# A change to a kernel

A Trainium2 kernel in Tile for eight cores. Each change is traced through the code before it is run; then its result is given, and at the end why.

## The inputs

From the reference program:

~~~python
kernel_name = 'mk_adj_resnorm_d4_adj_r2_60d617'
~~~

The reference program's inputs, by name, type and shape, before any split over the cores:

~~~text
x: bfloat16 [4096, 256]
adj: bfloat16 [4096, 4096]
L0_gnn_W1: bfloat16 [512, 256]
L0_gnn_b1: bfloat16 [256]
L0_gnn_W2: bfloat16 [512, 256]
L0_gnn_b2: bfloat16 [256]
L1_gnn_W: bfloat16 [8, 256, 32]
L1_gnn_b: bfloat16 [8, 32]
L2_gnn_W1: bfloat16 [128, 256]
L2_gnn_b1: bfloat16 [128]
L2_gnn_W2: bfloat16 [256, 128]
L2_gnn_b2: bfloat16 [256]
L3_gnn_W: bfloat16 [256, 256]
L3_gnn_b: bfloat16 [256]
~~~

## The kernel

This version passes the check below.

~~~python
import heapq
import concourse.bass as bass
from concourse import mybir
from concourse.libnrt import ArmIdentity, get_dma_mask_from_physical
from concourse.masks import make_identity
BF = mybir.dt.bfloat16
F32 = mybir.dt.float32
ACT = mybir.ActivationFunctionType
OP = mybir.AluOpType
R = 8
NT = 4
GROUP = [list(range(8))]
ARMS = 512
XW = 258
def input_shard_spec():
    return {"adj": (("core_a", "core_b", "hbm"), None)}
class Prog:
    def __init__(self):
        self.t = 0.0
        self.q = []
        self.n = 0
    def after(self, delay, fn):
        heapq.heappush(self.q, (self.t + delay, self.n, fn))
        self.n += 1
    def unit(self, dur, fn):
        while self.q and self.q[0][0] <= self.t + 1e-9:
            heapq.heappop(self.q)[2]()
        fn()
        self.t += dur
    def flush(self, upto=1e9):
        upto += self.t
        while self.q and self.q[0][0] <= upto:
            t, _, fn = heapq.heappop(self.q)
            self.t = max(self.t, t)
            fn()
def kernel(tc, ins, outs):
    nc = tc.nc
    out = outs[0]
    adj, x = ins["adj"], ins["x"]
    with (
        tc.sbuf_pool(name="res", bufs=1) as res,
        tc.sbuf_pool(name="tmp", bufs=5) as tmp,
        tc.psum_pool(name="agg", bufs=1) as aggp,
        tc.psum_pool(name="wps", bufs=2) as wpsp,
        tc.psum_pool(name="tps", bufs=2) as tpsp,
    ):
        def T(shape, dt, name, **kw):
            return res.tile(shape, dt, name=name, **kw)
        AT = [[T([128, 8, 256], BF, f"AT{h}_{c}") for c in range(4)] for h in range(2)]
        An = [T([128, 2, 1024], BF, f"An{h}") for h in range(2)]
        X = T([128, 32, XW], BF, "X", tag="X")
        xo = T([128, NT, 256], BF, "xo")
        W1 = T([128, 4, 256], BF, "W1")
        b1 = T([128, 256], BF, "b1")
        ident = T([128, 128], BF, "ident")
        ones = T([128, 128], BF, "ones")
        eps5 = T([128, 1], F32, "eps5")
        warm = T([128, 1], F32, "warm")
        FH = [T([128, R, XW], BF, f"FH{i}") for i in range(1, NT)]
        FH0 = [T([128, R, 128 + 2 * f], BF, f"FH0{f}") for f in range(2)]
        F1 = [T([128, R, 256], BF, f"F1{i}") for i in range(NT)]
        FU = [T([128, R, 128], BF, f"FU{i}") for i in range(NT)]
        F3 = [T([128, R, 256], BF, f"F3{i}") for i in range(1, NT)]
        F30 = [T([128, R, 128], BF, f"F30{f}") for f in range(2)]
        FO = [T([128, R, 256], BF, f"FO{i}") for i in range(NT)]
        bufs = FH0 + FH + F1 + FU + F30 + F3 + FO
        shared = {id(FH[1]): FH[2], id(F1[2]): F1[3]}
        slot, n_slots = {}, 0
        for b in bufs[:-NT]:
            slot[id(b)] = n_slots
            n_slots += id(b) not in shared
        fo_slot = [n_slots, n_slots, n_slots + 1, n_slots + 2, n_slots + 3]
        def blk(i, r, j):
            m = r * 4 + j
            return AT[i // 2][m // 8][:, m % 8, (i % 2) * 128:(i % 2 + 1) * 128]
        dr = T([128, NT, 2], F32, "dr")
        dg = T([128, NT, 2], F32, "dg")
        de = T([128, NT, 2], F32, "de")
        de2 = T([128, NT, 1], F32, "de2")
        sr = T([128, NT, 2], F32, "sr")
        zr = T([128, 256], BF, "zr")
        xr = T([128, 256], BF, "xr")
        sv = T([128, NT], F32, "sv")
        xT = [T([128, 2, 128], BF, f"xT{i}") for i in range(NT)]
        hT = [T([128, 2, 128], BF, f"hT{i}") for i in range(NT)]
        h = [T([128, XW], BF, f"h{i}") for i in range(NT)]
        xh = [T([128, 256], F32, f"xh{i}") for i in range(NT)]
        x1 = [T([128, 256], BF, f"x1{i}") for i in range(NT)]
        xb1 = [T([128, 256], F32, f"xb1{i}") for i in range(NT)]
        vbs = [T([128, 256], F32, f"vbs{i}") for i in range(NT)]
        ur = [T([128, 128], BF, f"ur{i}") for i in range(NT)]
        b1r = [T([128, 128], F32, f"b1r{i}") for i in range(NT)]
        z = [T([128, 256], F32, f"z{i}") for i in range(NT)]
        g3 = [T([128, 256], BF, f"g3{i}") for i in range(NT)]
        g30 = [T([128, 128], BF, f"g30{f}") for f in range(2)]
        xb3 = [T([128, 256], F32, f"xb3{i}") for i in range(NT)]
        W1T = T([128, 2, 128], BF, "W1T")
        W2T = T([128, 256], BF, "W2T")
        W3T = T([128, 2, 256], BF, "W3T")
        nb2 = T([128, 256], BF, "nb2")
        Wcc = T([128, 2, 256], BF, "Wcc")
        junk = T([128, 256], BF, "junk")
        vb2c = T([128, 256], F32, "vb2c")
        vb3c = T([128, 256], F32, "vb3c")
        bcc = T([128, 256], F32, "bcc")
        mm = nc.tensor.matmul
        V = nc.vector
        nc.vector.memset(b1[:], 0.0)
        nc.vector.memset(eps5[:], 1e-5)
        make_identity(nc, ident[:])
        nc.vector.memset(ones[:], 1.0)
        nc.vector.memset(X[:, :, 256:257], 1.0)
        with tc.manual_schedule():
            def rows(r0, n):
                return x[bass.ds(r0, n * 128), :].rearrange("(t p) f -> p t f", p=128)
            def ldx(eng, q):
                return eng.dma_start(out=X[:, q * 4:(q + 1) * 4, 0:256], in_=rows(q * 512, 4))
            def lda(hh, c, t0, t1):
                return nc.sync.dma_start(out=AT[hh][c][:, t0:t1], in_=adj[hh * 256:(hh + 1) * 256, c * 1024 + t0 * 128:c * 1024 + t1 * 128], transpose=True)
            def ldw(q):
                return nc.scalar.dma_start(out=W1[:, 2 * q:2 * q + 2], in_=ins["L0_gnn_W1"][q * 256:(q + 1) * 256, :].rearrange("(k p) f -> p k f", p=128))
            def behind(load, other):
                tc.add_manual_dep(load.ins, other.ins.name,
                                  mybir.DependencyInfo(mybir.DependencyClass.Sync, mybir.DependencyReason.DATA), reason="queue order")
            nc.scalar.dma_start(out=b1[0:1, :], in_=ins["L0_gnn_b1"].rearrange("(o f) -> o f", o=1))
            tr_ld, nat = [], []
            for hh in range(2):
                ldx(nc.sync, hh)
                nat.append(nc.sync.dma_start(out=An[hh][:], in_=adj[hh * 256:(hh + 1) * 256, 0:1024].rearrange("(a p) m -> p a m", p=128)))
            behind(nc.gpsimd.remote_dma_hostgen_rebase(), nat[0])
            for c in range(1, 4):
                for hh in range(2):
                    cuts = (0, 4, 8) if c == 3 else (0, 8)
                    for t0, t1 in zip(cuts, cuts[1:]):
                        tr_ld.append(lda(hh, c, t0, t1))
            behind(tr_ld[0], nat[0])
            pid = nc.scalar.partition_id()
            nc.scalar.dma_start(out=xo[:], in_=rows(pid * 512, 4))
            ldw(0)
            nc.scalar.activation(warm[:], eps5[:], ACT.Sqrt)
            cctx = tc.collective(replica_groups=GROUP, shared_outs=[b[:] for b in bufs], sems=n_slots + 4)
            cc = cctx.__enter__()
            held = []
            def bcast(buf, src, dst=None):
                sem = cc.sems[slot[id(buf)]]
                dst = buf[:] if dst is None else dst
                src = src if isinstance(src, bass.AP) else src[:]
                inc = cc.remote_dma_broadcast_einops(dst, src, remote_sem=sem, repeat="R p f -> S p R f")
                held.append((inc, dst))
                if id(buf) not in shared:
                    cc.wait_inc(sem, sum(n for n, _ in held), acquire=[d for _, d in held])
                    held.clear()
            P = Prog()
            def transp(dst, src_ap, nblk, copy=nc.scalar.copy):
                ps = tpsp.tile([128, nblk, 128], BF, name="tp", tag="tp")
                P.t += 0.066 * nblk
                for k in range(nblk):
                    nc.tensor.transpose(ps[:, k], src_ap[:, k * 128:(k + 1) * 128], ident[:])
                copy(dst, ps[:])
            def agg_ps(i):
                return aggp.tile([128, 512], F32, name=f"agg{i}")
            def evac(ps_ap, cols=256, parts=1):
                a = tmp.tile([128, cols], BF, name="ev", tag=f"ev{cols}")
                n = cols // parts
                for p in range(parts):
                    nc.scalar.copy(a[:, p * n:(p + 1) * n], ps_ap[:, p * n:(p + 1) * n])
                return a
            def wtile(dur=0.0):
                P.t += dur
                return wpsp.tile([128, 256], F32, name="w", tag="w")
            def moments(t):
                st = tmp.tile([128, 6], F32, name="st", tag="st")
                mv = tmp.tile([128, 2], F32, name="mv", tag="mv")
                V.bn_stats(st[:], t[:])
                V.bn_aggr(mv[:], st[:])
                return mv
            def rstd(var, scale=1.0, bias=None):
                sd = tmp.tile([128, 1], F32, name="sd", tag="sd")
                nc.scalar.activation(sd[:], var, ACT.Sqrt, scale=scale, bias=eps5[:] if bias is None else bias)
                V.reciprocal(sd[:], sd[:])
                return sd
            def std2(sd, q, sc, bi):
                nc.scalar.activation(sd[:, 0:1], q[:], ACT.Sqrt, scale=sc, bias=bi)
                nc.scalar.activation(sd[:, 1:2], q[:], ACT.Sqrt, bias=eps5[:])
            def variance(t):
                q = tmp.tile([128, 1], F32, name="q", tag="q")
                nc.scalar.activation(junk[:], t[:], ACT.Square, scale=1.0 / 16, accum_out=q[:])
                return q
            def norm(dst, t, mv, sd):
                V.tensor_scalar(dst, t[:], mv[:, 0:1], sd[:], op0=OP.subtract, op1=OP.mult)
            wu = tpsp.tile([128, 128], F32, name="wu", tag="tp")
            for _ in range(25):
                mm(wu[:], lhsT=ident[:], rhs=ident[:], start=True, stop=True)
            ps = [agg_ps(i) for i in range(2)]
            wpre = [wpsp.tile([128, 2, 256], F32, name="wpre", tag="w") for _ in range(2)]
            for i in range(NT):
                mm(wpre[i // 2][:, i % 2], lhsT=ones[:], rhs=b1[:], start=(i % 2 == 0), stop=False, skip_group_check=True)
            def l0a(i, c, rng=(0, 8)):
                for t in range(*rng):
                    mm(ps[i][:, 0:257], lhsT=AT[i // 2][c][:, t, (i % 2) * 128:(i % 2 + 1) * 128],
                       rhs=X[:, c * 8 + t, 0:257], start=(c == 0 and t == 0), stop=(c == 3 and t == 7))
            def pre0(i):
                for k in range(2):
                    mm(wpre[i // 2][:, i % 2], lhsT=xT[i][:, k], rhs=W1[:, k], start=False, stop=False, skip_group_check=True)
            def degs(pair):
                q = slice(pair[0], pair[0] + 2)
                for i in pair:
                    V.tensor_scalar_add(dg[:, i, 0:1], ps[i][:, 256:257], 1e-8)
                    V.tensor_scalar_add(dg[:, i, 1:2], ps[i][:, 256:257], 1.0)
                nz = tmp.tile([128, 2, 1], F32, name="nz", tag="nz")
                ez = tmp.tile([128, 2, 1], F32, name="ez", tag="ez")
                V.tensor_scalar(ez[:], dg[:, q, 1:2], 0.0, 1e30, op0=OP.is_equal, op1=OP.mult)
                V.tensor_scalar(nz[:], dg[:, q, 1:2], 0.0, None, op0=OP.not_equal)
                V.tensor_tensor(dg[:, q, 1:2], dg[:, q, 1:2], ez[:], op=OP.add)
                def root():
                    nc.scalar.activation(dr[:, q], dg[:, q], ACT.Sqrt)
                def fin():
                    V.reciprocal(dr[:, q], dr[:, q])
                    V.tensor_tensor(dr[:, q, 1:2], dr[:, q, 1:2], nz[:], op=OP.mult)
                    for i in pair:
                        V.tensor_copy(h[i][:, 256:257], dr[:, i, 1:2])
                return root, fin
            def tr0a(i, a, copy=nc.scalar.copy):
                aT = tmp.tile([128, 2, 128], BF, name="aT", tag="aT")
                transp(aT[:], a, 2, copy)
                return aT
            def m0a(i, aT):
                w = wpre[i // 2][:, i % 2]
                for k in range(2):
                    mm(w, lhsT=aT[:, k], rhs=W1[:, 2 + k], start=False, stop=(k == 1), skip_group_check=True)
            def h0a(i):
                w = wpre[i // 2][:, i % 2]
                if i:
                    V.tensor_scalar_max(h[i][:, 0:256], w, 0.0)
                    bcast(FH[i - 1], h[i])
                else:
                    V.tensor_scalar_max(h[0][:, 0:128], w[:, 0:128], 0.0)
                    bcast(FH0[0], h[0][:, 0:128])
                    V.tensor_scalar_max(h[0][:, 128:256], w[:, 128:256], 0.0)
            def dee(pair):
                q = slice(pair[0], pair[0] + 2)
                V.tensor_scalar(de[:, q], dg[:, q], 1e-5, None, op0=OP.mult)
                V.tensor_tensor(de2[:, q], de[:, q, 1:2], dg[:, q, 0:1], op=OP.mult)
                V.tensor_tensor(sr[:, q], dg[:, q], dr[:, q], op=OP.mult)
            def hx(i):
                transp(hT[i][:], h[i], 2)
                V.tensor_tensor(xh[i][:], xo[:, i], h[i][:, 0:256], op=OP.add)
            u = l0a
            for i in range(NT):
                V.memset(h[i][:, 257:258], 0.0)
            def c4(i, c):
                u(i, c, (0, 4))
                u(i + 1, c, (0, 4))
                u(i, c, (4, 8))
                u(i + 1, c, (4, 8))
            def xt(i):
                transp(xT[i][:], xo[:, i], 2, V.tensor_copy)
            def tp0(hh, g):
                if hh or g < 2:
                    pst = tpsp.tile([128, 2, 2, 128], BF, name="tp", tag="tp")
                else:
                    pst = aggp.tile([128, 2, 2, 256], BF, name=f"agg{g}")
                for t in range(2):
                    for a in range(2):
                        nc.tensor.transpose(pst[:, t, a, 0:128], An[hh][:, a, (2 * g + t) * 128:(2 * g + t + 1) * 128], ident[:])
                copy = V.tensor_copy if (g + hh) % 2 else nc.scalar.copy
                copy(AT[hh][0][:, 2 * g:2 * g + 2].rearrange("p t (a n) -> p t a n", a=2), pst[:, :, :, 0:128])
            def u2(i, g):
                u(i, 0, (2 * g, 2 * g + 2))
                u(i + 1, 0, (2 * g, 2 * g + 2))
            behind(ldx(nc.scalar, 2), nat[0])
            for g in range(4):
                tp0(0, g)
            behind(ldx(nc.gpsimd, 3), nat[1])
            for g in range(3):
                u2(0, g)
            tp0(1, 0)
            tp0(1, 1)
            u2(0, 3)
            ps += [agg_ps(i) for i in range(2, NT)]
            u2(2, 0)
            tp0(1, 2)
            u2(2, 1)
            tp0(1, 3)
            for q, t in ((4, 0), (5, 1), (6, 2), (7, 3)):
                behind(ldx(nc.scalar, q), tr_ld[t])
            behind(ldw(1), tr_ld[3])
            xt(0)
            u(2, 0, (4, 6))
            u(3, 0, (4, 6))
            xt(1)
            u(2, 0, (6, 8))
            u(3, 0, (6, 8))
            xt(2)
            pre0(0)
            xt(3)
            pre0(1)
            c4(0, 1)
            pre0(2)
            pre0(3)
            c4(2, 1)
            c4(0, 2)
            u(2, 2)
            u(3, 2)
            u(0, 3, (0, 4))
            u(1, 3, (0, 4))
            u(0, 3, (4, 8))
            a0 = evac(ps[0][:, 0:256])
            u(1, 3, (4, 8))
            a1 = evac(ps[1][:, 0:256])
            u(2, 3, (0, 1))
            aT0 = tr0a(0, a0, V.tensor_copy)
            u(2, 3, (1, 4))
            aT1 = tr0a(1, a1)
            m0a(0, aT0)
            h0a(0)
            root01, fin01 = degs((0, 1))
            u(2, 3, (4, 8))
            a2 = evac(ps[2][:, 0:256])
            root01()
            u(3, 3, (0, 3))
            m0a(1, aT1)
            fin01()
            bcast(FH0[1], h[0][:, 128:258])
            h0a(1)
            dee((0, 1))
            u(3, 3, (3, 6))
            aT2 = tr0a(2, a2)
            u(3, 3, (6, 8))
            a3 = evac(ps[3][:, 0:256])
            root23, fin23 = degs((2, 3))
            aTt = []
            def rest0():
                aTt.append(tr0a(3, a3))
                root23()
                fin23()
            def rest1():
                m0a(2, aT2)
                m0a(3, aTt[0])
                h0a(2)
                h0a(3)
                dee((2, 3))
            P.after(0.6, rest0)
            P.after(1.2, rest1)
            for i in range(NT):
                P.after(2.6 + 0.4 * i, lambda i=i: hx(i))
            WL = T([128, 32, XW], BF, "WL", tag="X")
            wl = WL[:].rearrange("p a b -> p (a b)")
            W2 = wl[:, 0:1024].rearrange("p (k f) -> p k f", k=4)
            Wc = wl[:, 1024:1536].rearrange("p (k h e) -> p k h e", k=2, h=8)
            Wcf = wl[:, 1024:1536].rearrange("p (k f) -> p k f", k=2)
            V1 = wl[:, 1536:1792]
            V2 = wl[:, 1792:2048]
            V3 = wl[:, 2048:2560].rearrange("p (k f) -> p k f", k=2)
            b2 = wl[:, 2560:2816]
            bc = wl[:, 2816:3072]
            vb1 = wl[:, 3072:3200]
            vb2 = wl[:, 3200:3456]
            vb3 = wl[:, 3456:3712]
            ld = nc.sync.dma_start
            ld(out=W2, in_=ins["L0_gnn_W2"].rearrange("(k p) f -> p k f", p=128))
            ld(out=b2, in_=ins["L0_gnn_b2"][:].partition_broadcast(128))
            ld(out=bc, in_=ins["L1_gnn_b"].rearrange("h e -> (h e)").partition_broadcast(128))
            for k in range(2):
                ld(out=Wc[:, k], in_=ins["L1_gnn_W"][:, k * 128:(k + 1) * 128, :].rearrange("h p e -> p h e"))
            ld(out=V1, in_=ins["L2_gnn_W1"][:, :])
            for k in range(2):
                ld(out=V2[:, k * 128:(k + 1) * 128], in_=ins["L2_gnn_W2"][k * 128:(k + 1) * 128, :])
            for k in range(2):
                ld(out=V3[:, k], in_=ins["L3_gnn_W"][k * 128:(k + 1) * 128, :])
            ld(out=vb1, in_=ins["L2_gnn_b1"][:].partition_broadcast(128))
            ld(out=vb2, in_=ins["L2_gnn_b2"][:].partition_broadcast(128))
            for k in range(2):
                ld(out=vb3[:, k * 128:(k + 1) * 128], in_=ins["L3_gnn_b"][k * 128:(k + 1) * 128].partition_broadcast(128))
            def centre(dst, src):
                st = tmp.tile([128, 6], F32, name="st", tag="st")
                mv = tmp.tile([128, 2], F32, name="mv", tag="mv")
                V.bn_stats(st[:], src)
                V.bn_aggr(mv[:], st[:])
                V.tensor_scalar(dst, src, mv[:, 0:1], None, op0=OP.subtract)
            def wprep():
                V.tensor_scalar(nb2[:], b2, -1.0, None, op0=OP.mult)
                for i in range(NT):
                    V.tensor_tensor(xh[i][:], xh[i][:], b2, op=OP.add)
            W2n = T([128, 256], BF, "W2n")
            W3n = T([128, 2, 256], BF, "W3n")
            def wc():
                for k in range(2):
                    centre(Wcc[:, k], Wcf[:, k])
                centre(bcc[:], bc)
            def w1t():
                transp(W1T[:], V1, 2)
                for i in range(NT):
                    V.tensor_scalar(b1r[i][:], vb1, dr[:, i, 1:2], None, op0=OP.mult)
            def w2t():
                transp(W2n[:].rearrange("p (k o) -> p k o", k=2), V2, 2)
                centre(W2T[:], W2n[:])
                centre(vb2c[:], vb2)
            def w3t(o):
                transp(W3n[:, :, o * 128:(o + 1) * 128], V3[:, o], 2)
                if o:
                    for k in range(2):
                        centre(W3T[:, k], W3n[:, k])
                    centre(vb3c[:], vb3)
            def stage(F, epi, kind, order):
                ps = [agg_ps(i) for i in range(NT)]
                dur = 0.265 if kind == "T1" else 0.53
                left = [2 * NT] * NT
                def unit(i, j, half):
                    first = left[i] == 2 * NT
                    last = left[i] == 1
                    if kind == "nat" and j == 0:
                        c = slice(128 * half, 128 + 129 * half)
                        for r in range(R):
                            mm(ps[i][:, c], lhsT=blk(i, r, j), rhs=FH0[half][:, r, 0:128 + half],
                               start=(first and r == 0), stop=False, skip_group_check=True)
                    elif kind == "T":
                        for r in range(R):
                            mm(ps[i][:, half * 128:(half + 1) * 128], lhsT=F(j, r, half), rhs=blk(i, r, j),
                               start=(first and r == 0), stop=(last and r == R - 1), skip_group_check=True)
                    else:
                        for r in range(4 * half, 4 * half + 4):
                            if kind == "nat":
                                mm(ps[i][:, 0:257], lhsT=blk(i, r, j), rhs=F[j - 1][:, r, 0:257],
                                   start=False, stop=(last and r == R - 1), skip_group_check=True)
                            else:
                                mm(ps[i][:, 0:128], lhsT=F[j][:, r], rhs=blk(i, r, j), start=(first and r == 0), stop=False)
                    left[i] -= 1
                for i, j, half in order:
                    P.unit(dur, lambda: unit(i, j, half))
                    if left[i] == 0:
                        epi(i, ps[i])
            I4 = range(NT)
            def halves(pairs):
                return [(i, j, q) for i, j in pairs for q in range(2)]
            ord22 = halves([(i, j) for j in (0, 1) for i in I4] + [(i, j) for i in I4 for j in (2, 3)])
            late0 = []
            def e0b(i, pst):
                a = evac(pst[:, 0:256])
                V.scalar_tensor_tensor(sv[:, i:i + 1], in0=pst[:, 256:257], scalar=dr[:, i, 1:2], in1=dr[:, i, 1:2], op0=OP.add, op1=OP.mult)
                aT = tmp.tile([128, 2, 128], BF, name="aT", tag="aT")
                w = wtile()
                def pre():
                    for k in range(2):
                        mm(w[:], lhsT=hT[i][:, k], rhs=W2[:, k], start=(k == 0), stop=False)
                def main():
                    for k in range(2):
                        mm(w[:], lhsT=aT[:, k], rhs=W2[:, 2 + k], start=False, stop=(k == 1))
                    t0 = tmp.tile([128, 256], F32, name="t0", tag="t0")
                    t = tmp.tile([128, 256], F32, name="t", tag="t")
                    V.tensor_tensor(t0[:], w[:], nb2[:], op=OP.max)
                    V.tensor_tensor(t[:], t0[:], xh[i][:], op=OP.add)
                    mv = moments(t)
                    def fin():
                        norm(x1[i][:], t, mv, rstd(mv[:, 1:2]))
                        bcast(F1[i], x1[i])
                        if i == NT - 1:
                            for n, fn in enumerate(late0):
                                P.after(0.8 * n, fn)
                    P.after(1.6, fin)
                    def res1():
                        xm = tmp.tile([128, 256], F32, name="xm", tag="xm")
                        centre(xm[:], x1[i][:])
                        V.tensor_tensor(xb1[i][:], xm[:], bcc[:], op=OP.add)
                    late0.append(res1)
                    late0.append(lambda: V.tensor_scalar(vbs[i][:], vb2c[:], sv[:, i:i + 1], None, op0=OP.mult))
                P.after(0, pre)
                def tr():
                    if i < NT - 1:
                        transp(aT[:], a, 2)
                    else:
                        ps = tpsp.tile([128, 2, 128], BF, name="tp", tag="tp")
                        P.t += 0.132
                        for k in range(2):
                            nc.tensor.transpose(ps[:, k], a[:, k * 128:(k + 1) * 128], ident[:])
                        for k in range(2):
                            nc.scalar.copy(aT[:, k], ps[:, k])
                P.after(0.6, tr)
                P.after(1.9 if i < NT - 1 else 1.4, main)
            P.after(5.0, wprep)
            P.after(5.5, wc)
            P.after(8.0, w1t)
            P.after(9.0, w2t)
            P.after(10.0, lambda: w3t(0))
            P.after(11.0, lambda: w3t(1))
            stage(FH, e0b, "nat", [(i, 0, q) for q in range(2) for i in I4] + ord22[8:])
            def e1(i, pst):
                a = evac(pst[:, 0:256], parts=2 if i > 1 else 1)
                t = tmp.tile([128, 256], BF, name="tb", tag="tb")
                tT = tmp.tile([128, 2, 128], BF, name="tT", tag="tT")
                def main():
                    w = wtile(0.263)
                    for k in range(2):
                        mm(w[:], lhsT=a[:, k * 128:(k + 1) * 128], rhs=Wcc[:, k], start=(k == 0), stop=(k == 1))
                    V.tensor_tensor(t[:], w[:], xb1[i][:], op=OP.add)
                    q = variance(t)
                    sd = tmp.tile([128, 2], F32, name="sd2", tag="sd2")
                    if i:
                        std2(sd, q, dg[:, i, 1:2], de[:, i, 1:2])
                    mains.append(i)
                    while late1:
                        late1.pop()()
                    def tr():
                        transp(tT[:], t, 2)
                        if i == 0:
                            std2(sd, q, dg[:, i, 1:2], de[:, i, 1:2])
                    def um():
                        V.reciprocal(sd[:], sd[:])
                        w = wtile(0.132)
                        for k in range(2):
                            mm(w[:, 0:128], lhsT=tT[:, k], rhs=W1T[:, k], start=(k == 0), stop=(k == 1))
                        V.scalar_tensor_tensor(ur[i][:], in0=w[:, 0:128], scalar=sd[:, 0:1], in1=b1r[i][:], op0=OP.mult, op1=OP.add)
                        bcast(FU[i], ur[i])
                        def res2():
                            V.scalar_tensor_tensor(z[i][:], in0=t[:], scalar=sd[:, 1:2], in1=vbs[i][:], op0=OP.mult, op1=OP.add)
                            if i == 0:
                                V.tensor_scalar(zr[:], z[0][:], sr[:, 0, 1:2], None, op0=OP.mult)
                        if i + 1 not in mains and i < NT - 1:
                            late1.append(res2)
                        else:
                            res2()
                    P.after(0.85, tr)
                    P.after(2.6 if 0 < i < NT - 1 else 2.0, um)
                P.after(0.5 if i else 0.6, main)
            late1, mains = [], []
            stage(lambda j, r, f: F1[j][:, r, f * 128:(f + 1) * 128], e1, "T", ord22)
            def e2(i, pst):
                mm(pst[:, 0:128], lhsT=ur[i][:], rhs=ident[:], start=False, stop=True)
                P.t += 0.066
                a = evac(pst[:, 0:128], 128)
                if i == 0:
                    P.t += 0.131
                    w = tpsp.tile([128, 256], F32, name="w0", tag="tp")
                    mm(w[:], lhsT=ident[:], rhs=zr[:], start=True, stop=False)
                else:
                    w = None
                def main():
                    q = tmp.tile([128, 1], F32, name="q", tag="q")
                    if i == 0:
                        P.t += 0.131
                        mm(w[:], lhsT=a[:], rhs=W2T[:], start=False, stop=True)
                        t = w
                    else:
                        wi = wtile(0.131)
                        mm(wi[:], lhsT=a[:], rhs=W2T[:], start=True, stop=True)
                        t = tmp.tile([128, 256], F32, name="t", tag="t")
                        V.scalar_tensor_tensor(t[:], in0=wi[:], scalar=dr[:, i, 1:2], in1=z[i][:], op0=OP.mult, op1=OP.add)
                    def sq():
                        nc.scalar.activation(junk[:], t[:], ACT.Square, scale=1.0 / 16, accum_out=q[:])
                    def fin():
                        sd = rstd(q[:], dg[:, i, 0:1], de[:, i, 0:1] if i else de2[:, 0])
                        if i:
                            V.tensor_scalar(g3[i][:], t[:], sd[:], None, op0=OP.mult)
                            bcast(F3[i - 1], g3[i])
                        else:
                            for f in range(2):
                                c = slice(f * 128, (f + 1) * 128)
                                V.tensor_scalar(g30[f][:], t[:, c], sd[:], None, op0=OP.mult)
                                bcast(F30[f], g30[f])
                        def late():
                            s3 = rstd(q[:], bias=None if i else de[:, 0, 1:2])
                            V.scalar_tensor_tensor(xb3[i][:], in0=t[:], scalar=s3[:], in1=vb3c[:], op0=OP.mult, op1=OP.add)
                            if i == NT - 1:
                                V.tensor_scalar(xr[:], xb3[i][:], sr[:, i, 0:1], None, op0=OP.mult)
                        P.after(4.5, late)
                    if i:
                        P.after(0.75, sq)
                    else:
                        sq()
                    P.after(1.3 if i else 0.2, fin)
                P.after(0.5 if i else 0.4, main)
            stage(FU, e2, "T1", ord22)
            outv = out.rearrange("(r t p) f -> t p r f", p=128, t=NT)
            SUB = [(0, 0, 128), (1, 0, 128), (2, 0, 128), (3, 0, 64), (3, 64, 64)]
            ps3 = [[agg_ps(k)] * 2 for k in range(NT)] + [[agg_ps(0), agg_ps(1)]]
            a3 = [tmp.tile([128, 2, 128], BF, name="a3", tag="a3") for _ in range(NT)]
            t3 = [tmp.tile([128, 256], F32, name="t", tag="t") for _ in range(NT)]
            left3 = [2 * NT] * 5
            fleft = [NT, NT]
            final = []
            def unit3(k, j, f):
                i, c0, n = SUB[k]
                if k < 4:
                    first, last = left3[k] == 2 * NT, left3[k] == 1
                else:
                    first, last = fleft[f] == NT, fleft[f] == 1
                    fleft[f] -= 1
                for r in range(R):
                    lhsT = F3[j - 1][:, r, f * 128:(f + 1) * 128] if j else F30[f][:, r]
                    mm(ps3[k][f][:, f * 128 + c0:f * 128 + c0 + n], lhsT=lhsT, rhs=blk(i, r, j)[:, c0:c0 + n],
                       start=(first and r == 0), stop=(last and r == R - 1), skip_group_check=True)
                left3[k] -= 1
            w4 = []
            def last_half(f):
                i, c0, n = SUB[4]
                if not w4:
                    w4.append(tpsp.tile([128, 256], F32, name="w4", tag="tp"))
                    mm(w4[0][:], lhsT=ident[:], rhs=xr[:], start=True, stop=False)
                nc.scalar.copy(a3[i][:, f, c0:c0 + n], ps3[4][f][:, f * 128 + c0:f * 128 + c0 + n])
            def last_mm(f):
                i, c0, n = SUB[4]
                mm(w4[0][0:c0 + n], lhsT=a3[i][:, f, 0:c0 + n], rhs=W3T[:, f], start=False, stop=(f == 1))
            def e3(k):
                i, c0, n = SUB[k]
                rows = slice(c0, c0 + n)
                fold = k == 4
                if fold:
                    last_half(1)
                else:
                    for f in range(2):
                        nc.scalar.copy(a3[i][:, f, rows], ps3[k][f][:, f * 128 + c0:f * 128 + c0 + n])
                def main():
                    if fold:
                        last_mm(1)
                        wi = w4[0]
                    else:
                        wi = wtile(0.263)
                        for f in range(2):
                            mm(wi[0:c0 + n], lhsT=a3[i][:, f, 0:c0 + n], rhs=W3T[:, f], start=(f == 0), stop=(f == 1))
                    q = tmp.tile([128, 1], F32, name="q", tag="q")
                    sd = tmp.tile([128, 1], F32, name="sd", tag="sd")
                    if fold:
                        t = wi[rows]
                    else:
                        t = t3[i][rows]
                        V.scalar_tensor_tensor(t, in0=wi[rows], scalar=dr[rows, i, 0:1], in1=xb3[i][rows], op0=OP.mult, op1=OP.add)
                    def fin():
                        nc.scalar.activation(junk[rows], t, ACT.Square, scale=1.0 / 16, accum_out=q[rows])
                        nc.scalar.activation(sd[rows], q[rows], ACT.Sqrt, bias=de[rows, i, 0:1] if fold else eps5[rows])
                        V.reciprocal(sd[rows], sd[rows])
                        V.tensor_scalar(FO[i][rows, 0], t, sd[rows], None, op0=OP.mult)
                        final.append((k, i, rows))
                    P.after(0.6, fin)
                P.after(0.5, main)
            ord3 = ([(k, 0, f) for f in range(2) for k in (0, 1, 2)]
                    + [(k, 1, f) for k in (0, 1) for f in range(2)]
                    + [(k, j, f) for k in (0, 1) for j in (2, 3) for f in range(2)]
                    + [(2, j, f) for j in (1, 2, 3) for f in range(2)]
                    + [(3, j, f) for j in I4 for f in range(2)]
                    + [(4, j, f) for f in range(2) for j in I4])
            P.flush(0.05)
            for k, j, f in ord3:
                P.unit(0.53 * SUB[k][2] / 128, lambda: unit3(k, j, f))
                if k == 4 and left3[4] == NT:
                    last_half(0)
                    P.after(0.5, lambda: last_mm(0))
                if left3[k] == 0:
                    e3(k)
            P.flush()
            place = {}
            for n in range(ARMS):
                one = ArmIdentity(n, n=ARMS)
                place[n // 128, one.logical] = one.pa
            for arm in tc.SwitchCoreId([mybir.EngineType.Pool, mybir.EngineType.SP], n=ARMS):
                first = arm.logical - arm.logical % R
                node = int(arm) // 128
                root = place[node, first]
                masks = [get_dma_mask_from_physical(place[node, first + r].phys, root.phys) for r in range(R)]
                if arm.logical == first:
                    inc = sum(m.bit_count() for m in masks[1:])
                    cc.wait_inc(cc.sems[fo_slot[0]], 2 * inc, acquire=[FO[i][rows] for _, i, rows in final[:2]])
                    for k, i, rows in final[2:]:
                        cc.wait_inc(cc.sems[fo_slot[k]], inc, acquire=[FO[i][rows]])
                    for k, i, rows in final:
                        nc.sync.dma_start(out=outv[i][rows], in_=FO[i][rows])
                else:
                    for k, i, rows in final:
                        cc.remote_dma(FO[i][rows, arm.logical % R], FO[i][rows, 0], remote_sem=cc.sems[fo_slot[k]],
                                      pid=root.pnc, routing_id=root.rid, dma_engine_mask=masks[arm.logical % R])
            cctx.__exit__(None, None, None)
~~~

## The check

Each version is built for the chip and then run in the instruction-level simulator with its race detector on. The run must end, and the outputs must be finite and agree with the reference within bounds. A version can fail by a data race, a semaphore race, a deadlock, NaN or inf, wrong values, a read of memory that it has not written, or a refusal by the build. The simulator fills memory that was never written with NaN and refuses most reads of bytes that still belong to an earlier tile. Tile gives a tile its slot at its first write; tiles of one tag take their slots in the order in which the code first writes them, while other ready work may be reordered; a deadlock over slots is found when the kernel is built.

## Change 1, to the kernel above

~~~diff
--- before.py
+++ after.py
@@ -83,7 +83,9 @@
         sv = T([128, NT], F32, "sv")
         xT = [T([128, 2, 128], BF, f"xT{i}") for i in range(NT)]
         hT = [T([128, 2, 128], BF, f"hT{i}") for i in range(NT)]
-        h = [T([128, XW], BF, f"h{i}") for i in range(NT)]
+        h = [T([128, 256], BF, f"h{i}") for i in range(NT)]
+        gl = [T([128, XW], BF, f"gl{i}") for i in range(NT)]
+        W2 = T([128, 4, 256], BF, "W2")
         xh = [T([128, 256], F32, f"xh{i}") for i in range(NT)]
         x1 = [T([128, 256], BF, f"x1{i}") for i in range(NT)]
         xb1 = [T([128, 256], F32, f"xb1{i}") for i in range(NT)]
@@ -128,6 +130,7 @@
                 ldx(nc.sync, hh)
                 nat.append(nc.sync.dma_start(out=An[hh][:], in_=adj[hh * 256:(hh + 1) * 256, 0:1024].rearrange("(a p) m -> p a m", p=128)))
             behind(nc.gpsimd.remote_dma_hostgen_rebase(), nat[0])
+            behind(ldx(nc.gpsimd, 3), nat[1])
             for c in range(1, 4):
                 for hh in range(2):
                     cuts = (0, 4, 8) if c == 3 else (0, 8)
@@ -218,7 +221,7 @@
                     V.reciprocal(dr[:, q], dr[:, q])
                     V.tensor_tensor(dr[:, q, 1:2], dr[:, q, 1:2], nz[:], op=OP.mult)
                     for i in pair:
-                        V.tensor_copy(h[i][:, 256:257], dr[:, i, 1:2])
+                        V.tensor_copy(gl[i][:, 256:257], dr[:, i, 1:2])
                 return root, fin
             def tr0a(i, a, copy=nc.scalar.copy):
                 aT = tmp.tile([128, 2, 128], BF, name="aT", tag="aT")
@@ -229,25 +232,32 @@
                 for k in range(2):
                     mm(w, lhsT=aT[:, k], rhs=W1[:, 2 + k], start=False, stop=(k == 1), skip_group_check=True)
             def h0a(i):
-                w = wpre[i // 2][:, i % 2]
+                V.tensor_scalar_max(h[i][:], wpre[i // 2][:, i % 2], 0.0)
+            def g0a(i):
+                w = tpsp.tile([128, 256], F32, name="g", tag="tp")
+                P.t += 0.263
+                for k in range(2):
+                    mm(w[:], lhsT=hT[i][:, k], rhs=W2[:, 2 + k], start=(k == 0), stop=(k == 1))
                 if i:
-                    V.tensor_scalar_max(h[i][:, 0:256], w, 0.0)
-                    bcast(FH[i - 1], h[i])
+                    nc.scalar.copy(gl[i][:, 0:256], w[:])
                 else:
-                    V.tensor_scalar_max(h[0][:, 0:128], w[:, 0:128], 0.0)
-                    bcast(FH0[0], h[0][:, 0:128])
-                    V.tensor_scalar_max(h[0][:, 128:256], w[:, 128:256], 0.0)
+                    nc.scalar.copy(gl[0][:, 0:128], w[:, 0:128])
+                    bcast(FH0[0], gl[0][:, 0:128])
+                    nc.scalar.copy(gl[0][:, 128:256], w[:, 128:256])
+            def pre(i):
+                P.t += 0.263
+                for k in range(2):
+                    mm(psb[i][:, 0:256], lhsT=hT[i][:, k], rhs=W2[:, k], start=(k == 0), stop=False, skip_group_check=True)
             def dee(pair):
                 q = slice(pair[0], pair[0] + 2)
                 V.tensor_scalar(de[:, q], dg[:, q], 1e-5, None, op0=OP.mult)
                 V.tensor_tensor(de2[:, q], de[:, q, 1:2], dg[:, q, 0:1], op=OP.mult)
                 V.tensor_tensor(sr[:, q], dg[:, q], dr[:, q], op=OP.mult)
             def hx(i):
-                transp(hT[i][:], h[i], 2)
-                V.tensor_tensor(xh[i][:], xo[:, i], h[i][:, 0:256], op=OP.add)
+                V.tensor_tensor(xh[i][:], xo[:, i], h[i][:], op=OP.add)
             u = l0a
             for i in range(NT):
-                V.memset(h[i][:, 257:258], 0.0)
+                V.memset(gl[i][:, 257:258], 0.0)
             def c4(i, c):
                 u(i, c, (0, 4))
                 u(i + 1, c, (0, 4))
@@ -271,7 +281,6 @@
             behind(ldx(nc.scalar, 2), nat[0])
             for g in range(4):
                 tp0(0, g)
-            behind(ldx(nc.gpsimd, 3), nat[1])
             for g in range(3):
                 u2(0, g)
             tp0(1, 0)
@@ -317,36 +326,54 @@
             root01, fin01 = degs((0, 1))
             u(2, 3, (4, 8))
             a2 = evac(ps[2][:, 0:256])
+            u(3, 3, (0, 2))
+            transp(hT[0][:], h[0], 2, V.tensor_copy)
+            m0a(1, aT1)
             root01()
-            u(3, 3, (0, 3))
-            m0a(1, aT1)
+            h0a(1)
+            u(3, 3, (2, 6))
+            g0a(0)
+            aT2 = tr0a(2, a2, V.tensor_copy)
+            u(3, 3, (6, 8))
             fin01()
-            bcast(FH0[1], h[0][:, 128:258])
-            h0a(1)
-            dee((0, 1))
-            u(3, 3, (3, 6))
-            aT2 = tr0a(2, a2)
-            u(3, 3, (6, 8))
+            bcast(FH0[1], gl[0][:, 128:258])
             a3 = evac(ps[3][:, 0:256])
+            psb = [agg_ps(i) for i in range(NT)]
+            transp(hT[1][:], h[1], 2)
+            pre(0)
+            m0a(2, aT2)
+            h0a(2)
+            g0a(1)
+            bcast(FH[0], gl[1])
+            aT3 = tr0a(3, a3, V.tensor_copy)
+            pre(1)
             root23, fin23 = degs((2, 3))
-            aTt = []
+            root23()
             def rest0():
-                aTt.append(tr0a(3, a3))
-                root23()
+                transp(hT[2][:], h[2], 2)
+                m0a(3, aT3)
+                h0a(3)
                 fin23()
             def rest1():
-                m0a(2, aT2)
-                m0a(3, aTt[0])
-                h0a(2)
-                h0a(3)
+                g0a(2)
+                pre(2)
+                bcast(FH[1], gl[2])
+            def rest2():
+                transp(hT[3][:], h[3], 2)
+                dee((0, 1))
                 dee((2, 3))
-            P.after(0.6, rest0)
-            P.after(1.2, rest1)
+            def rest3():
+                g0a(3)
+                pre(3)
+                bcast(FH[2], gl[3])
+            rest0()
+            P.after(0.5, rest1)
+            P.after(0.6, rest2)
+            P.after(1.2, rest3)
             for i in range(NT):
                 P.after(2.6 + 0.4 * i, lambda i=i: hx(i))
             WL = T([128, 32, XW], BF, "WL", tag="X")
             wl = WL[:].rearrange("p a b -> p (a b)")
-            W2 = wl[:, 0:1024].rearrange("p (k f) -> p k f", k=4)
             Wc = wl[:, 1024:1536].rearrange("p (k h e) -> p k h e", k=2, h=8)
             Wcf = wl[:, 1024:1536].rearrange("p (k f) -> p k f", k=2)
             V1 = wl[:, 1536:1792]
@@ -358,7 +385,7 @@
             vb2 = wl[:, 3200:3456]
             vb3 = wl[:, 3456:3712]
             ld = nc.sync.dma_start
-            ld(out=W2, in_=ins["L0_gnn_W2"].rearrange("(k p) f -> p k f", p=128))
+            ld(out=W2[:], in_=ins["L0_gnn_W2"].rearrange("(k p) f -> p k f", p=128))
             ld(out=b2, in_=ins["L0_gnn_b2"][:].partition_broadcast(128))
             ld(out=bc, in_=ins["L1_gnn_b"].rearrange("h e -> (h e)").partition_broadcast(128))
             for k in range(2):
@@ -403,7 +430,7 @@
                         centre(W3T[:, k], W3n[:, k])
                     centre(vb3c[:], vb3)
             def stage(F, epi, kind, order):
-                ps = [agg_ps(i) for i in range(NT)]
+                ps = psb if kind == "nat" else [agg_ps(i) for i in range(NT)]
                 dur = 0.265 if kind == "T1" else 0.53
                 left = [2 * NT] * NT
                 def unit(i, j, half):
@@ -413,7 +440,7 @@
                         c = slice(128 * half, 128 + 129 * half)
                         for r in range(R):
                             mm(ps[i][:, c], lhsT=blk(i, r, j), rhs=FH0[half][:, r, 0:128 + half],
-                               start=(first and r == 0), stop=False, skip_group_check=True)
+                               start=False, stop=False, skip_group_check=True)
                     elif kind == "T":
                         for r in range(R):
                             mm(ps[i][:, half * 128:(half + 1) * 128], lhsT=F(j, r, half), rhs=blk(i, r, j),
@@ -436,47 +463,24 @@
             ord22 = halves([(i, j) for j in (0, 1) for i in I4] + [(i, j) for i in I4 for j in (2, 3)])
             late0 = []
             def e0b(i, pst):
-                a = evac(pst[:, 0:256])
                 V.scalar_tensor_tensor(sv[:, i:i + 1], in0=pst[:, 256:257], scalar=dr[:, i, 1:2], in1=dr[:, i, 1:2], op0=OP.add, op1=OP.mult)
-                aT = tmp.tile([128, 2, 128], BF, name="aT", tag="aT")
-                w = wtile()
-                def pre():
-                    for k in range(2):
-                        mm(w[:], lhsT=hT[i][:, k], rhs=W2[:, k], start=(k == 0), stop=False)
-                def main():
-                    for k in range(2):
-                        mm(w[:], lhsT=aT[:, k], rhs=W2[:, 2 + k], start=False, stop=(k == 1))
-                    t0 = tmp.tile([128, 256], F32, name="t0", tag="t0")
-                    t = tmp.tile([128, 256], F32, name="t", tag="t")
-                    V.tensor_tensor(t0[:], w[:], nb2[:], op=OP.max)
-                    V.tensor_tensor(t[:], t0[:], xh[i][:], op=OP.add)
-                    mv = moments(t)
-                    def fin():
-                        norm(x1[i][:], t, mv, rstd(mv[:, 1:2]))
-                        bcast(F1[i], x1[i])
-                        if i == NT - 1:
-                            for n, fn in enumerate(late0):
-                                P.after(0.8 * n, fn)
-                    P.after(1.6, fin)
-                    def res1():
-                        xm = tmp.tile([128, 256], F32, name="xm", tag="xm")
-                        centre(xm[:], x1[i][:])
-                        V.tensor_tensor(xb1[i][:], xm[:], bcc[:], op=OP.add)
-                    late0.append(res1)
-                    late0.append(lambda: V.tensor_scalar(vbs[i][:], vb2c[:], sv[:, i:i + 1], None, op0=OP.mult))
-                P.after(0, pre)
-                def tr():
-                    if i < NT - 1:
-                        transp(aT[:], a, 2)
-                    else:
-                        ps = tpsp.tile([128, 2, 128], BF, name="tp", tag="tp")
-                        P.t += 0.132
-                        for k in range(2):
-                            nc.tensor.transpose(ps[:, k], a[:, k * 128:(k + 1) * 128], ident[:])
-                        for k in range(2):
-                            nc.scalar.copy(aT[:, k], ps[:, k])
-                P.after(0.6, tr)
-                P.after(1.9 if i < NT - 1 else 1.4, main)
+                t = tmp.tile([128, 256], F32, name="t", tag="t")
+                V.tensor_tensor(t[:], pst[:, 0:256], nb2[:], op=OP.max)
+                V.tensor_tensor(t[:], t[:], xh[i][:], op=OP.add)
+                mv = moments(t)
+                def fin():
+                    norm(x1[i][:], t, mv, rstd(mv[:, 1:2]))
+                    bcast(F1[i], x1[i])
+                    if i == NT - 1:
+                        for n, fn in enumerate(late0):
+                            P.after(0.8 * n, fn)
+                P.after(0.8, fin)
+                def res1():
+                    xm = tmp.tile([128, 256], F32, name="xm", tag="xm")
+                    centre(xm[:], x1[i][:])
+                    V.tensor_tensor(xb1[i][:], xm[:], bcc[:], op=OP.add)
+                late0.append(res1)
+                late0.append(lambda: V.tensor_scalar(vbs[i][:], vb2c[:], sv[:, i:i + 1], None, op0=OP.mult))
             P.after(5.0, wprep)
             P.after(5.5, wc)
             P.after(8.0, w1t)
~~~

### Trace

1. The hunks, in order.
 a. `h[i]` shrinks to `[128, 256]`. New `res` tiles are `gl[i]` `[128, XW]` (four) and `W2` `[128, 4, 256]`.
 b. `behind(ldx(nc.gpsimd, 3), nat[1])` moves ahead of the transposing loads; its old line goes (later hunk).
 c. `fin` writes `gl[i][:, 256:257]`.
 d. `h0a` becomes one relu. New `g0a` (PSUM tag `tp`) multiplies `hT` by `W2[:, 2:4]`, copies to `gl` and, for i=0, broadcasts FH0[0]. New `pre` writes `psb[i][:, 0:256]`. `hx` loses its transpose.
 e. The tail of layer 0 is reordered: `psb` tiles (tags agg0..agg3), and `rest0` to `rest3`.
 f. The view `W2 = wl[:, 0:1024]...` goes, and its load becomes `ld(out=W2[:], ...)` in the same place.
 g. `stage` uses `psb` for "nat", with `start=False` on its j=0 matmuls.
 h. `e0b` loses evac, transpose, W2 matmuls, `wtile` and tag `t0`.

2. Space. `gl` adds 4 × 516 = 2064 bytes, `W2` adds 2048, and `h` drops 16: about 4.1 KB per partition before padding. Tag `t0` (`[128, 256]` F32, 5 bufs) gives back 5120 bytes. The sum does not grow. PSUM keeps 4 agg banks + 2 `w` + 2 `tp` = 8, because `name="g"` uses tag `tp` and `psb` uses the agg tags.

3. Moved X load. `nat[1]` is appended in the loop just above, so the index exists. The X load with `q` = 3 is chunks 12..15, read by `c4(0, 1)` with t=4..7, long after. It is issued from Pool after the rebase. This closes on the code.

4. `gl` bytes. Columns 0:256 come from `g0a`, 256 from `fin`, 257 from `V.memset(gl[i][:, 257:258], 0.0)`. For i=0, `bcast(FH0[0], gl[0][:, 0:128])` follows the copy of that half; `bcast(FH0[1], gl[0][:, 128:258])` follows `g0a(0)` and `fin01()`. For i=1, `bcast(FH[0], gl[1])` follows `g0a(1)` and `fin01()`. For i=2 and 3, `fin23()` in `rest0()` runs before `rest1` and `rest3`. All bytes have a writer. Broadcast order is FH0[0], FH0[1], FH[0], FH[1], FH[2], as before, so the shared slot of FH[1] and FH[2] keeps its `held` sequence.

5. `psb` and accumulation bits. Is `pre(i)` emitted before the first "nat" matmul on bank i, now that those have `start=False`? `pre(0)` and `pre(1)` are direct. With P.t = 0 at `rest0()`'s end, unit (0,0,0) takes 0.53. At 0.53 `rest1` (due 0.5) is popped and adds 0.526, giving 1.056; then `rest2` (due 0.6) adds 0.132, giving 1.188, short of 1.2. Unit (1,0,0) ends at 1.718. Before unit (2,0,0), `rest3` is popped and emits `pre(3)`. Thus `pre(2)` precedes (2,0,0) and `pre(3)` precedes (3,0,0).
 The Trainium skill's PSUM page says a starting matmul clears the bits of the whole bank for its quadrants. `pre` starts on columns 0:256, so column 256 has a clear bit; the half-1 matmul for r=0 overwrites it and r=1..7 add. That is the degree-like sum wanted in `pst[:, 256:257]`.
 `psb[0]` reuses agg0 after `a0` and `degs((0, 1))` read it; `psb[2]` and `psb[3]` are first written after `degs((2, 3))`. No cycle appears here.

6. `W2`, the new name. Who writes it before the first read? The listed writers are one line only: `ld(out=W2[:], in_=ins["L0_gnn_W2"]...)`. It stands after `ld = nc.sync.dma_start`, which stands after `P.after(2.6 + 0.4 * i, ...)` and the `WL` tile.
 The first reader is `g0a(0)`, called directly after `u(3, 3, (2, 6))`: `mm(w[:], lhsT=hT[i][:, k], rhs=W2[:, 2 + k], ...)`. That is a plain Python call, not a `P.after` callback, so its matmuls are traced there.

7. Trace order by hand: `g0a(0)` (reads W2[:, 2], W2[:, 3]), `pre(0)` (reads W2[:, 0], W2[:, 1]), `g0a(1)`, `pre(1)`, then `rest0()`, then the `P.after` lines, then `WL`, then the load. Only `g0a(2)`, `pre(2)`, `g0a(3)` and `pre(3)` are deferred: they pop inside `stage`, after the load.
 So eight matmuls read `W2` ahead of its only write in program order.

8. Could another line fill it? `ldw(0)` and `ldw(1)` write `W1`. No memset names `W2`. The name binding does not rescue it either: `W2 = T(...)` is the only assignment left, so the closures see the fresh tile, and Python raises no unbound-name error.

9. Could scheduling move the load forward? Tile tracks read and write order through access history in trace order, so these reads come before the write and the load must wait for them (write after read). Under `manual_schedule` nothing printed reverses that. Also, a tile gets its slot at its first write, and here its first access is a read. Whether the build or the simulator objects, the object is a read of memory never written.

10. Race question. The later load is ordered behind the reads by that dependency, so this is not an unordered pair.

11. Remaining places. `e0b` reads `nb2` and `xh` at once. The first `e0b` follows 8 + 8 + 4 = 20 units of 0.53, about 10.6, while `wprep` is due at 5.0 and the last `hx` at 3.8, so the writers come first. `V.tensor_tensor(t[:], pst[:, 0:256], nb2[:], ...)` has a single PSUM input, which is legal by the PSUM page. For its slot, `e1`'s first `wtile` waits only for `wpre` readers, all earlier. `dee` in `rest2` runs well before `std2`.

12. Weighing. The arithmetic rearrangement, PSUM bits, broadcasts and slots close. One fault is certain on every schedule: `g0a(0)`, `pre(0)`, `g0a(1)` and `pre(1)` use `W2` before the line that loads it. The forecast is a failure on an unwritten read.

Verdict before the run: it reads memory that it has not written, or goes out of bounds (chance of passing: 3 in 100).

### Result

The version read memory that it had not written, or went out of bounds.

~~~text
concourse.bass_interp.WorkerFailure: Worker process crashed during simulation: 1 (exit code 1), 2 (exit code 1), 3 (exit code 1), 4 (exit code 1), 5 (exit code 1), 6 (exit code 1), 7 (exit code 1), 8 (exit code 1)
Worker 1 raised RuntimeError: Attempt to read data for sbuf tensor W2_173 (id: 70) accessed memory that's uninitialized
(The other workers' errors are in this exception's `raised`, and on stderr.)
~~~

## Trying a fix

Steps 6 and 7 found this fault: the uninitialized SBUF tensor W2_173 (id 70) of Worker 1 is the new `W2`, read by `g0a(0)` before its only load. The repair must load `W2` before that call; beside `ldw(1)` its siblings already load.

~~~diff
--- before.py
+++ after.py
@@ -295,4 +295,5 @@
                 behind(ldx(nc.scalar, q), tr_ld[t])
             behind(ldw(1), tr_ld[3])
+            behind(nc.scalar.dma_start(out=W2[:], in_=ins["L0_gnn_W2"].rearrange("(k p) f -> p k f", p=128)), tr_ld[3])
             xt(0)
             u(2, 0, (4, 6))
@@ -386,5 +387,4 @@
             vb3 = wl[:, 3456:3712]
             ld = nc.sync.dma_start
-            ld(out=W2[:], in_=ins["L0_gnn_W2"].rearrange("(k p) f -> p k f", p=128))
             ld(out=b2, in_=ins["L0_gnn_b2"][:].partition_broadcast(128))
             ld(out=bc, in_=ins["L1_gnn_b"].rearrange("h e -> (h e)").partition_broadcast(128))
~~~

The load fills all four blocks of `W2` ahead of `g0a(0)` and every `pre`, so all sixteen matmuls depend on it. `W2` has its own slot, so no wait on `X` arises and the space total stays. `tr_ld` has eight entries and index 3 already serves `ldw(1)`, so no cycle appears. The remaining risk is a second fault hidden behind the read, most likely in the PSUM bits of `psb` or the deferred order, both of which close on recounting. Chance of passing: 88 in 100.

The patched version passed the check.

The run confirms that loading `W2` ahead of `g0a(0)` cures the fault with the whole rearrangement kept; the patched version was not run on a chip. The second fault that the forecast held possible did not show. The load's own `behind(..., tr_ld[3])` is not needed for the cure, since the matmuls wait for the load itself with or without that edge. By the code a load beside `ldw(0)` would also stand before every reader. Neither variant was run.

## Why change 1 failed

The check decides the case: memory never written may not be read by matmuls such as these, and Tile takes dependencies from program order, so a later load can only wait behind such reads. Before the change `W2` was a view of `WL` whose readers ran only inside `stage`, after the load. By the code a chip would be harmed (not run): leftover SBUF bytes would enter the matmuls, and the broadcasts of `FH0[0]`, `FH0[1]` and `FH[0]` would send the products to all cores.

The trace in hindsight. The forecast was right, and steps 6 and 7 decided it. Step 9 left open whether the build or the simulator would object; the result shows that the simulator did. The failing version was built, which agrees with the space count of step 2. The failing run does not settle the closings of steps 3 to 5 and 11, but the patched version keeps those lines and passes. The trace named no second fault, and none showed.

To carry over. When a change moves a consumer of a weight earlier, or turns a deferred callback into a direct call, check that the load still stands before the first read in program order, sorting readers into those emitted at once and those queued.
